# A change to a kernel

A Trainium2 kernel in raw Bass. Each change is traced through the code before it is run; then its result is given, and at the end why.

## The inputs

From the reference program:

~~~python
kernel_name = 'mk_seq_preln_d2_jaxref_r4_711fb6'
~~~

The reference program's inputs, by name, type and shape:

~~~text
L0_attn_x: float32 [4, 1024, 256]
L0_attn_W_attn: float32 [256, 768]
L0_attn_b_attn: float32 [768]
L0_attn_W_proj: float32 [256, 256]
L0_attn_b_proj: float32 [256]
L0_ffn_wqkv: float32 [2, 256, 1536]
L0_ffn_q_scale: float32 [2, 64]
L0_ffn_k_scale: float32 [2, 64]
L0_ffn_wo: float32 [2, 512, 256]
L0_ffn_ln_g: float32 [2, 256]
L0_ffn_ln_b: float32 [2, 256]
L0_ffn_w1: float32 [2, 256, 1364]
L0_ffn_b1: float32 [2, 1364]
L0_ffn_w2: float32 [2, 682, 256]
L0_ffn_b2: float32 [2, 256]
L1_attn_W_in: float32 [256, 1024]
L1_attn_conv_w: float32 [4, 512]
L1_attn_conv_b: float32 [512]
L1_attn_W_x: float32 [512, 48]
L1_attn_W_dt: float32 [16, 512]
L1_attn_b_dt: float32 [512]
L1_attn_A_log: float32 [512, 16]
L1_attn_D: float32 [512]
L1_attn_W_out: float32 [512, 256]
L1_ffn_w_router: float32 [256, 32]
L1_ffn_w_gate: float32 [32, 256, 256]
L1_ffn_w_up: float32 [32, 256, 256]
L1_ffn_w_down: float32 [32, 256, 256]
~~~

## The kernel

This version passes the check below. Parts that the changes do not touch are left out, as marked.

~~~python
from contextlib import ExitStack
from itertools import accumulate
import numpy as np
import concourse.bass as bass
from concourse import mybir
from concourse.alu_op_type import AluOpType as ALU
ACT = mybir.ActivationFunctionType
AX = mybir.AxisListType
F32 = mybir.dt.float32
BF16 = mybir.dt.bfloat16
I32 = mybir.dt.int32
U32 = mybir.dt.uint32
P = 128
SEQS, SEQ, DIM = 4, 1024, 256
TOKENS = SEQS * SEQ
TILES = TOKENS // P
CHUNK = 512
CHUNKS = TOKENS // CHUNK
CT = CHUNK // P
KD = DIM // P
EPS = 1e-5
HEADS, HD = 16, 16
GROUPS = 4
GH = HEADS // GROUPS
GW = GH * HD
NEG = -1e30
class Count:
    def __init__(self, sem, n, unroll=2, ahead=2):
        self.sem, self.n, self.unroll, self.ahead = sem, n, unroll, ahead
# ... lines 30 to 35 left out
class Transfers:
    def __init__(self, even, odd, n):
        self.sems, self.n = (even, odd), 16 * n
    def prime(self, eng):
        for sem in self.sems:
            eng.sem_inc(sem, self.n)
    def done(self, i, u, k=None):
        return self.sems[u], i * self.n + (self.n + (self.n if k is None else 16 * k))
    def before(self, i, u):
        return self.sems[u], i * self.n + self.n
class Pool_:
# ... lines 47 to 52 left out
    def sb(self, name, shape, dt=F32):
        return self.ctx.enter_context(self.nc.sbuf_tensor(f"{self.tag}_{name}", shape, dt))
    def ps(self, name, shape, dt=F32):
        return self.ctx.enter_context(self.nc.psum_tensor(f"{self.tag}_{name}", shape, dt))
    def sem(self, name):
        self.sems.append(self.nc.alloc_semaphore(f"{self.tag}_{name}"))
        return self.sems[-1]
    def transfers(self, name, n=1):
        return Transfers(self.sem(name + "_even"), self.sem(name + "_odd"), n)
    def count(self, name, n, unroll=2, ahead=2):
# ... lines 63 to 82 left out
def start_of(eng, i, u, size, n=2):
# ... lines 84 to 94 left out
        self.sp, self.passed = sp, passed
    def wait_ge(self, sem, value):
        self.sp.wait_ge(sem, value)
        self.sp.sem_inc(self.passed, 1)
class Norm:
# ... lines 100 to 125 left out
    def normalise(self, nc, out, x, u, t):
        return nc.vector.tensor_scalar(out, x, self.mean_var[:, u, t, 0:1], self.rstd[:, u, t:t + 1],
                                       ALU.subtract, ALU.mult)
def phase_qkv(nc, T):
    with ExitStack() as ctx:
        a = Pool_(nc, ctx, "A")
        K = CHUNKS
        PER_SEQ = SEQ // CHUNK
# ... lines 134 to 146 left out
        parts = a.sb("parts", [P, 2, 3, 4, CHUNK], BF16)
# ... lines 148 to 160 left out
        turned = a.sem("turned")
# ... lines 162 to 169 left out
        qk_stored = [a.sem(f"qk_stored_{u}") for u in range(2)]
        v_stored = [a.sem(f"v_stored_{u}") for u in range(2)]
        block = ctx.enter_context(nc.Block())
        def reached(eng, sem, value):
            if value > 0:
                eng.wait_ge(sem, value)
        @block.sync
        def _(sp):
# ... lines 178 to 181 left out
            def store(c):
                u, seq, at = c % 2, c // PER_SEQ, c % PER_SEQ * CHUNK
                sp.wait_ge(v_ready, 2 * c + 2)
                for g in range(GROUPS):
                    row = seq * GROUPS * SEQ + g * SEQ + at
                    sp.dma_start(T["v"][row:row + CHUNK, :].rearrange("(t p) d -> p t d", p=P),
                                 v[:, u, :, g * GW:(g + 1) * GW]).then_inc(v_stored[u], 16)
# ... lines 189 to 197 stand in the diff
            load(2)
            for c in range(K):
                if c + 3 < K:
# ... lines 201 to 207 stand in the diff
            nc.gpsimd.memset(power[:, :], -0.5).then_inc(power_ready, 1)
# ... lines 209 to 213 left out
                nc.gpsimd.tensor_tensor(rstd[:, c % 2, :], spread[:, :], power[:, :], ALU.pow).then_inc(rstd_ready, 1)
# ... lines 215 to 221 stand in the diff
                                        ).then_inc(third_ready, 1)
# ... lines 223 to 229 left out
        def _(dve):
# ... lines 231 to 239 left out
            def normalise(c):
                dve.wait_ge(rstd_ready, c + 1)
                reached(dve, turned, c - 1)
                for t in range(CT):
                    last = nc.vector.tensor_scalar(xn[:, c % 2, t, :], x[:, c % 3, t, :], mean_var[:, c % 2, t, 0:1],
                                                   rstd[:, c % 2, t:t + 1], ALU.subtract, ALU.mult)
                last.then_inc(xn_ready, 1)
            def rests(c, ms):
                u = c % 2
                reached(dve, third_ready, c - 1)
                for m in ms:
                    dve.wait_ge(first_ready, 4 * c + m + 1)
                    nc.vector.scalar_tensor_tensor(rest[:, u, m, :], p_qk[:, m, :], bias_qk[:, m:m + 1],
                                                   parts[:, u, 0, m, :], ALU.add, ALU.subtract).then_inc(rest_ready, 1)
# ... lines 254 to 275 left out
        def _(act):
            act.dma_start(w[:, :, :], T["w_attn"].rearrange("(k p) n -> p k n", p=P)).then_inc(w_loaded, 16)
            act.dma_start(bias_qk[:, :], T["b_attn"][0:2 * DIM].rearrange("(m p) -> p m", p=P)).then_inc(bias_loaded, 16)
            act.dma_start(bias_v[:, :], T["b_attn"][2 * DIM:3 * DIM].rearrange("(a n) -> a n", a=1)
                          .broadcast_to([P, DIM])).then_inc(bias_loaded, 16)
            def put_xT(c):
                act.wait_ge(turned, c + 1)
                reached(act, v_product, 2 * (c - 1))
                nc.scalar.copy(xT[:, c % 2, :, :], pT[:, :, :]).then_inc(xT_ready, 1)
            put_xT(0)
# ... lines 286 to 292 stand in the diff
                                         ).then_inc(first_ready, 1)
# ... lines 294 to 296 left out
        def _(pe):
            def turn(c):
# ... lines 299 to 304 left out
                last.then_inc(turned, 1)
# ... lines 306 to 325 left out
            for c in range(K):
                project_qk(c)
# ... lines 328 to 333 stand in the diff
    bf16 = mybir.dt.np(BF16)
    q_rows = np.zeros((4, GH, SEQ), bf16)
    q_rows[0] = q_rows[3] = 1.0
    k_rows = np.zeros((GROUPS, 4, GH, SEQ), np.float32)
    k_rows[:, 1:3] = 1.0
# ... lines 339 to 345 stand in the diff
    spread = np.zeros((P, P), np.float32)
    for h in range(GH):
        spread[32 * h + 16, 32 * h:32 * h + 32] = 1.0
    seqs = lambda t: np.ascontiguousarray(np.concatenate([t] * SEQS), np.float32)
    return {"q_rows": q_rows, "k_rows": seqs(k_rows.reshape(GROUPS * 4, GH, SEQ)).astype(bf16),
            "centre": seqs(centre.reshape(GROUPS, 32)),
            "key_bias": seqs(key_bias), "future": np.stack([future, future.T.copy()]), "spread": spread}
def phase_attention(nc, T, local):
    with ExitStack() as ctx:
# ... lines 355 to 369 stand in the diff
            for e in range(NE):
                if e == TURN and g + 1 < NG:
                    stream += [("turn", g + 1, 0), ("turn", g + 1, 1)]
# ... lines 373 to 382 stand in the diff
        future = a.sb("future", [P, 2, P])
        future_b = a.sb("future_b", [P, 2, P], BF16)
        q = a.sb("q", [P, SETS, GH, SEQ], BF16)
        k = a.sb("k", [P, SETS, GH, SEQ], BF16)
        v_raw = a.sb("v_raw", [P, SETS, QB, GW])
# ... lines 388 to 396 stand in the diff
        zt = a.sb("zt", [P, 2, 512])
# ... lines 398 to 402 left out
        yT = a.sb("yT", [P, 2, KD, SEQ])
# ... lines 404 to 406 left out
        stats = a.sb("stats", [P, 2, 6])
# ... lines 408 to 416 stand in the diff
        v_ready = a.sem("v_ready")
        scored = a.sem("scored")
        maxed = a.sem("maxed")
        shift_ready = a.sem("shift_ready")
        q_shifted = a.sem("q_shifted")
        scored_T = a.sem("scored_T")
        exped = a.sem("exped")
        weighted = a.sem("weighted")
        taken = a.sem("taken")
# ... lines 426 to 438 left out
        z_stored = [a.sem(f"z_stored_{b}") for b in range(2)]
# ... lines 440 to 461 stand in the diff
            return STEPS * (f // 2) + (FIRST if f % 2 == 0 else STEPS)
        max_use, unit_use = {}, {}
# ... lines 464 to 474 stand in the diff
            return 4 * unit[0] + unit[1]
        @block.sync
        def _(sp):
# ... lines 478 to 490 stand in the diff
                sem = loaded[u]
                sp.dma_start(v_raw[:, u, :, :], T["v"][g * SEQ:(g + 1) * SEQ, :].rearrange("(t p) d -> p t d", p=P)
                             ).then_inc(sem, 16)
                sp.dma_start(centre[:, u, :], T["centre"][g:g + 1, :].broadcast_to([P, QB * GH])).then_inc(sem, 16)
                sp.dma_start(key_bias[:, u, :, :].rearrange("p a b -> p (a b)"), T["key_bias"][g * P:(g + 1) * P, :]
                             ).then_inc(sem, 16)
            def load(g):
# ... lines 498 to 517 stand in the diff
                sp.wait_ge(yn_ready, f + 1)
                if i >= 2:
                    sp.wait_ge(scored, unit_use[i - 2, 3] + 1)
                for h in range(GH):
                    at = g % 2 * GW + HD * h
                    sp.dma_start(yT[at:at + HD, i % 2, g % GROUPS // 2, 512 * (f % 2):512 * (f % 2) + 512],
                                 yn[32 * h:32 * h + HD, f % 2, :]).then_inc(stored[f % 2], 16)
# ... lines 525 to 535 left out
                             ).then_inc(z_stored[c % 2], 16)
# ... lines 537 to 543 stand in the diff
            for g in range(NG):
                if g + 3 < NG:
# ... lines 546 to 566 left out
            for b in range(2):
                sp.wait_ge(stored[b], 64 * NG)
                sp.wait_ge(x1_stored[b], 16 * SEQS)
                sp.wait_ge(z_stored[b], 16 * SEQS)
            sp.wait_ge(first_row, 16)
# ... lines 572 to 577 stand in the diff
            def values(g):
                u = g % SETS
# ... lines 580 to 606 left out
            for g in range(NG):
# ... lines 608 to 620 left out
                if g == NG - 1:
                    add_bias(2 * SEQS - 1)
                divide(2 * g + 1)
            for unit in tail_units:
# ... lines 625 to 666 stand in the diff
# ... lines 667 to 669 left out
            def add(unit):
                i, j = unit
                n, use, c = order_of(unit), unit_use[unit], 2 * i + j // 2
# ... lines 673 to 679 stand in the diff
                    last = nc.vector.bn_stats(stats[:, t, :], part[:, t, :])
                last.then_inc(stats_ready, 1)
                dve.wait_ge(stats_ready, n + 1)
                for t in range(2):
                    last = nc.vector.bn_aggr(mean_var[:, n % 2, t, :], stats[:, t, :])
                last.then_inc(var_ready, 1)
            def normalise(unit):
                i, j = unit
                n, c = order_of(unit), 2 * i + j // 2
                dve.wait_ge(rstd_ready, n + 1)
                reached(dve, z_stored[c % 2], 16 * (c // 2))
                for t in range(2):
                    at = j % 2 * 2 + t
                    last = nc.vector.tensor_scalar(z[:, c % 2, at, :], x[:, c % 2, at, :], mean_var[:, n % 2, t, 0:1],
                                                   rstd[:, n % 2, t:t + 1], ALU.subtract, ALU.mult)
                last.then_inc(z_ready, 1)
# ... lines 696 to 715 stand in the diff
            for unit in tail_units:
                add(unit)
            for unit in tail_units:
# ... lines 719 to 737 stand in the diff
                if at == 0:
                    act.wait_ge(loaded[g % SETS], loaded_by(g))
                x = NE * g + at
                reached(act, weighted, (x - PROBS) // GH + 1)
                nc.scalar.activation(probs[:, x % PROBS, skip:512], p_exp[:, n % SCORES, skip:512], ACT.Exp,
                                     bias=key_bias[:, g % SETS, kb - 4 * Q + 4, h:h + 1], scale=0.25
                                     ).then_inc(exped, 1)
        @block.tensor
        def _(pe):
            pe.wait_ge(cast, 1)
# ... lines 748 to 788 stand in the diff
                Q, kb, h = exp_units[e]
                u = g % SETS
                skip = width(Q, kb)
# ... lines 792 to 800 stand in the diff
                last.then_inc(scored_T, 1)
            def weigh(g, step):
                Q, kb, _ = exp_units[GH * step]
                u = g % SETS
                skip = width(Q, kb)
# ... lines 806 to 816 stand in the diff
            for n in range(NM):
                score(n)
            for n, (kind, g, at) in enumerate(stream):
                if kind == "turn":
# ... lines 821 to 833 stand in the diff
LH, LD, WIN = 8, 64, 128
INNER = LH * LD
HALF_D = LD // 2
def rope_tables():
    half = np.arange(0, LD, 2).astype(np.float32)
# ... lines 839 to 844 left out
    rows = [cos * scale, cos * scale, -sin * scale, sin * scale, cos / scale, cos / scale, -sin / scale, sin / scale]
    table = np.concatenate(rows, 1).astype(np.float32)
    own = np.where(np.arange(P)[None] > np.arange(P)[:, None], NEG, 0.0)
    before = np.where(np.arange(P)[None] < np.arange(P)[:, None], NEG, 0.0)
# ... lines 849 to 854 left out
def phase_window(nc, T, layer, local, feed):
    with ExitStack() as ctx:
        a = Pool_(nc, ctx, f"D{layer}")
        BLOCKS = SEQ // P
        PAIRS = LH // 2
        ident, band, wqkv, wo, factor, rope = local.ident, local.band, local.wqkv, local.wo, local.factor, local.rope
        base, before = local.base, local.before
# ... lines 862 to 884 left out
        yT = a.sb("yT", [P, PAIRS, P])
# ... lines 886 to 900 left out
        squared = [a.sem(f"squared_{n}") for n in "qk"]
        norm_ready = [a.sem(f"norm_ready_{n}") for n in "qk"]
        inverse_ready = a.sem("inverse_ready")
        rq_ready = a.sem("rq_ready")
        ab_ready = [a.sem(f"ab_ready_{n}") for n in "qk"]
# ... lines 906 to 913 left out
        exped = a.sem("exped")
# ... lines 915 to 929 left out
        def reached(eng, sem, value):
            if value > 0:
                eng.wait_ge(sem, value)
# ... lines 933 to 990 left out
        def _(dve):
# ... lines 992 to 994 left out
            def rotate(i, m):
                lo, hi = slice(0, HALF_D), slice(HALF_D, LD)
                src = p_qk[:, m, :].rearrange("p (h d) -> p h d", h=LH)
# ... lines 998 to 1018 left out
            def maxima(i):
# ... lines 1020 to 1169 left out
            def score(i):
                pe.wait_ge(qkT_ready, i + 1)
                reached(pe, yT_ready, i)
                for n in range(2):
                    for m in range(4 * n, 4 * n + 4):
                        strip = slice(LD * (m % 2), LD * (m % 2) + LD)
                        last = nc.tensor.matmul(scores[:, place[m], :, :].rearrange("p a b -> p (a b)"),
                                                qkT[strip, 0, m // 2, i % 2, :],
                                                qkT[strip, 1, m // 2, :, :].rearrange("p a b -> p (a b)"),
                                                start=True, stop=True)
                    last.then_inc(scored, 1)
# ... lines 1181 to 1238 left out
FM = -(-HID // P)
FW = [min(P, HID - m * P) for m in range(FM)]
def phase_feed_forward(nc, T, layer, last_layer, feed, local):
    with ExitStack() as ctx:
        a = Pool_(nc, ctx, f"E{layer}")
        src, dst = T["z1"], T["x2"] if last_layer else T["z"]
        off = 0 if last_layer else 1
        full = (FM - 1) * P
        REST, HALF = HID - full, CHUNK // 2
        ident, w1, w2, gain, shift, b1, b2 = feed.ident, feed.w1, feed.w2, feed.gain, feed.shift, feed.b1, feed.b2
# ... lines 1249 to 1268 left out
        cleared = a.sem("cleared")
# ... lines 1270 to 1275 left out
        turned = a.sem("turned")
# ... lines 1277 to 1284 left out
        def reached(eng, sem, value):
            if value > 0:
                eng.wait_ge(sem, value)
# ... lines 1288 to 1347 left out
            def normalise(i):
                u = i % 2
                dve.wait_ge(rstd_ready, i + 1)
                reached(dve, turned, i - 1)
                for t in range(CT):
                    last = nc.vector.tensor_scalar(hn[:, u, t, :], h[:, u, t, :], mean_var[:, u, t, 0:1],
                                                   rstd[:, u, t:t + 1], ALU.subtract, ALU.mult)
                last.then_inc(hn_ready, 1)
# ... lines 1356 to 1460 left out
NS, RANK = 16, DIM // 16
TAPS = 4
def phase_front(nc, T):
    with ExitStack() as ctx:
        a = Pool_(nc, ctx, "F")
        K = CHUNKS
# ... lines 1467 to 1469 left out
        USES = 2 * XT + len(ON_PE)
# ... lines 1471 to 1507 left out
        cleared = a.sem("cleared")
# ... lines 1509 to 1515 left out
        turned = a.sem("turned")
# ... lines 1517 to 1542 left out
        def reached(eng, sem, value):
            if value > 0:
                eng.wait_ge(sem, value)
# ... lines 1546 to 1666 left out
            def normalise(k):
                u = k % 2
                dve.wait_ge(rstd_ready, k + 1)
                reached(dve, turned, KD * k)
                for t in range(CT):
                    last = nc.vector.tensor_scalar(xn[:, t, :], x[:, u, t, :], mean_var[:, u, t, 0:1],
                                                   rstd[:, u, t:t + 1], ALU.subtract, ALU.mult)
                last.then_inc(xn_ready, 1)
# ... lines 1675 to 1820 left out
            def project(k, j):
                n = USES * k + j
                pe.wait_ge(xT_ready, KD * (k + 1))
                read_out(pe, n - BANKS)
                for c in range(KD):
                    last = nc.tensor.matmul(p_o[:, n % BANKS, :], w[:, c, j * P:(j + 1) * P], xT[:, k % 2, c, :],
                                            start=c == 0, stop=c == KD - 1)
                last.then_inc(made, 1)
# ... lines 1829 to 1886 left out
        units = [(g, s) for g in range(len(tiles)) for s in range(NS)]
# ... lines 1888 to 1893 left out
        before = {c: list(accumulate((k == c for k in kind), initial=0)) for c in "TDP"}
# ... lines 1895 to 1901 left out
        skip = a.sb("skip", [P, XT])
# ... lines 1903 to 1915 left out
        part = a.sb("part", [P, 3, SEQ])
# ... lines 1917 to 1934 left out
        turned = a.sem("turned")
# ... lines 1936 to 1939 left out
        def reached(eng, sem, value):
            if value > 0:
                eng.wait_ge(sem, value)
# ... lines 1943 to 2156 left out
            def add(n, src, done):
                g, s = units[n]
                skip_term(g)
                for c in range(2):
                    last = nc.tensor.matmul(p_y[:, c, :], minus[:, :], src[:, c * CHUNK:(c + 1) * CHUNK],
                                            start=False, stop=s == NS - 1)
                last.then_inc(done, 1)
# ... lines 2164 to 2185 left out
SLOTS = EXPERTS * CAPACITY
ROW = 2 * DIM + 2
def phase_moe(nc, T):
    with ExitStack() as ctx:
        a = Pool_(nc, ctx, "I")
        K, XB, RING, XE, YR = CHUNKS, 4, 12, 8, 4
        QUAD, HR = 4, 8
        QUADS = EXPERTS // QUAD
        SUM, GATE, TOKEN = slice(DIM, 2 * DIM), 2 * DIM, 2 * DIM + 1
        REST = CAPACITY - P
# ... lines 2196 to 2211 left out
        row = a.sb("row", [P, XB, CT, ROW])
# ... lines 2213 to 2266 left out
        turned = a.sem("turned")
# ... lines 2268 to 2292 left out
        def reached(eng, sem, value):
            if value > 0:
                eng.wait_ge(sem, value)
# ... lines 2296 to 2403 left out
            def normalise(c):
                dve.wait_ge(rstd_ready, c + 1)
                reached(dve, scattered[c % XB], 16 * CT * (c // XB))
                reached(dve, base_ready, c - XB + 1)
                reached(dve, sum_stored[c % XB], 16 * (c // XB))
                for t in range(CT):
                    last = nc.vector.tensor_scalar(row[:, c % XB, t, 0:DIM], x3[:, c % 2, t, :], mean_var[:, c % 2, t, 0:1],
                                                   rstd[:, c % 2, t:t + 1], ALU.subtract, ALU.mult)
                last.then_inc(xt_ready, 1)
# ... lines 2413 to 2528 left out
            def load_rows(e):
                b, at = e % XE, e * CAPACITY
                reached(act, xe_turned, e - XE + 1)
                if e >= XE:
                    act.wait_ge(y_ready, y_use(e - XE) + 1)
                reached(act, tokens_ready, e - XE + 1)
                act.dma_start(xe[:, b, :], T["slots_x"][at:at + P, :]).then_inc(xe_loaded[b], 16)
# ... lines 2536 to 2576 left out
            def project(c):
                u = c % 2
                pe.wait_ge(yg_loaded[u], 16 * (c // 2 + 1))
                reached(pe, x3_ready, c - 1)
                for t in range(CT):
                    for k in range(XT):
                        last = nc.tensor.matmul(p_out[:, u, t, :], ygT[:, u, k, t * P:(t + 1) * P], w[:, k, :],
                                                start=k == 0, stop=k == XT - 1)
                last.then_inc(product, 1)
# ... lines 2586 to 2708 left out
        sb = lambda name, shape: ctx.enter_context(nc.sbuf_tensor(f"LA_{name}", shape, F32))
# ... lines 2710 to 2716 left out
        self.before = sb("before", [P, 4, P])
# ... lines 2718 to 2750 left out
        sb = lambda name, shape: ctx.enter_context(nc.sbuf_tensor(f"FA_{name}", shape, F32))
# ... lines 2752 to 2755 left out
        self.shift = sb("shift", [P, KD])
# ... lines 2757 to 2767 left out
        u, tok, src = i % 2, i * CHUNK, T["z1"]
# ... lines 2769 to 2780 left out
        one = lambda ap: ap.rearrange("(p m) -> p m", m=1)
# ... lines 2782 to 2818 left out
    arrays, T = {}, {}
# ... lines 2820 to 2823 left out
        T[name] = nc.dram_tensor(f"in_{name}", a.shape, mybir.dt.from_np(a.dtype), kind="ExternalInput").ap()
    for name, shape in _BETWEEN.items():
        T[name] = nc.dram_tensor(f"between_{name}", shape, F32, kind="Internal").ap()
    for name in ("q_parts", "k_parts"):
        T[name] = nc.dram_tensor(f"between_{name}", (3 * SEQS * DIM, SEQ), BF16, kind="Internal").ap()
# ... lines 2829 to 2832 left out
~~~

## The check

Each version is built for the chip and then run in the instruction-level simulator with its race detector on. The run must end, and the outputs must be finite and agree with the reference within bounds. A version can fail by a data race, a semaphore race, a deadlock, NaN or inf, wrong values, a read of memory that it has not written, or a refusal by the build. The simulator fills memory that was never written with NaN and refuses most reads of bytes that still belong to an earlier tile. The race detector takes semaphore waits and drains, with what follows from them, as order. Queue order serves between TensorE's matmuls and transposes, except in the row-tile case below; on another engine it does not order a compute instruction's write after an earlier compute instruction's read, whatever the distance. It also counts as data races, when nothing orders them, two engines on one PSUM bank and 32-partition quadrant, reads included; two matmuls from different row tiles of one tiling mode into one bank and quadrant; and two Pool instructions in which different Q7 cores both read or both write the same 16 partitions, the cores being counted from each operand's start partition. A wait on an engine's compute instruction covers its earlier compute instructions. Most reads of SBUF or PSUM bytes last written under another tensor's name are refused, padding included.

## Change 1, to the kernel above

~~~diff
--- before.py
+++ after.py
@@ -189,9 +189,11 @@
                 for part, ready in enumerate((first_ready, second_ready, third_ready)):
                     sp.wait_ge(ready, 4 * (c + 1) if part == 0 else c + 1)
                     for n, name in enumerate(("q_parts", "k_parts")):
-                        row = seq * DIM + part * SEQS * DIM
-                        sp.dma_start(T[name][row:row + DIM, at:at + CHUNK].rearrange("(m p) t -> p m t", p=P),
-                                     parts[:, u, part, 2 * n:2 * n + 2, :]).then_inc(qk_stored[u], 16)
+                        kept = 2 - part if n else part
+                        for m in range(KD):
+                            row = (seq * KD + m) * 3 * P
+                            rows = T[name][row:row + 3 * P, at:at + CHUNK].rearrange("(h n d) t -> n h d t", n=3, d=HD)
+                            sp.dma_start(rows[kept], parts[:, u, part, 2 * n + m, :]).then_inc(qk_stored[u], 16)
             load(0)
             sp.dma_start(ident[:, :], T["ident"][:, :]).then_inc(ident_loaded, 16)
             load(1)
@@ -201,7 +203,7 @@
                     load(c + 3)
                 store(c)
             for u in range(2):
-                sp.wait_ge(qk_stored[u], 96 * K // 2)
+                sp.wait_ge(qk_stored[u], 192 * K // 2)
                 sp.wait_ge(v_stored[u], 16 * GROUPS * K // 2)
         @block.gpsimd
         def _(pool):
@@ -215,7 +217,7 @@
             def split(c):
                 u = c % 2
                 pool.wait_ge(rest_ready, 4 * (c + 1))
-                reached(pool, qk_stored[u], 96 * (c // 2))
+                reached(pool, qk_stored[u], 192 * (c // 2))
                 nc.gpsimd.tensor_copy(parts[:, u, 1, :, :], rest[:, u, :, :]).then_inc(second_ready, 1)
                 pool.wait_ge(second_ready, c + 1)
                 nc.gpsimd.tensor_tensor(parts[:, u, 2, :, :], rest[:, u, :, :], parts[:, u, 1, :, :], ALU.subtract
@@ -286,7 +288,7 @@
             act.wait_ge(bias_loaded, 32)
             for c in range(K):
                 u = c % 2
-                reached(act, qk_stored[u], 96 * (c // 2))
+                reached(act, qk_stored[u], 192 * (c // 2))
                 for m in range(4):
                     act.wait_ge(qk_product, 4 * c + m + 1)
                     nc.scalar.activation(parts[:, u, 0, m, :], p_qk[:, m, :], ACT.Identity, bias=bias_qk[:, m:m + 1]
@@ -328,6 +330,7 @@
                 if c + 1 < K:
                     turn(c + 1)
                 project_v(c)
+QB_ORDER = [1, 3, 2, 6, 5, 7, 0, 4]
 def attention_tables():
     slope = 0.5 ** np.arange(1, HEADS + 1)
     j = np.arange(SEQ)
@@ -339,7 +342,7 @@
     k_rows[:, 0] = (4 * slope[:, None] * (j - j % 8)).reshape(GROUPS, GH, SEQ)
     k_rows[:, 3] = (4 * slope[:, None] * (j % 8)).reshape(GROUPS, GH, SEQ)
     middle = 512 * (np.arange(8) // 4) + 256
-    centre = (4 * middle[:, None] * slope.reshape(GROUPS, 1, GH)).reshape(GROUPS, 1, 32)
+    centre = (4 * middle[QB_ORDER] * slope.reshape(GROUPS, GH, 1)).reshape(GROUPS, 1, 32)
     key = np.arange(P)[:, None] + 128 * (np.arange(8) - 4)[None] - 256
     key_bias = (key[None, :, :, None] * slope.reshape(GROUPS, 1, 1, GH)).reshape(GROUPS * P, 32)
     future = np.where(np.arange(P)[None] > np.arange(P)[:, None], NEG, 0.0).astype(np.float32)
@@ -355,15 +358,31 @@
         a = Pool_(nc, ctx, "B")
         QB = SEQ // P
         NG = SEQS * GROUPS
-        max_units = [(qb, kc, h) for qb in range(QB) for kc in range(1 + qb // 4) for h in range(GH)]
+        position = [QB_ORDER.index(qb) for qb in range(QB)]
+        FIRST_BANK, LAST_BANK = [(1, 0, 1), (3, 0, 3)], [(5, 4, 1), (7, 4, 3)]
+        SLOTS_M, DIAGONAL = 9, 3
+        def off(qb, pair):
+            return [(qb, 0, 4)], SLOTS_M * position[qb] + 4, pair
+        early_off = [(FIRST_BANK, 8, pair) for pair in range(2)]
+        late_off = ([off(qb, pair) for qb in range(4, QB) for pair in range(2)]
+                    + [([(2, 0, 2), (6, 4, 2)], SLOTS_M * position[2] + 7, pair) for pair in range(2)]
+                    + [(LAST_BANK, SLOTS_M * position[5] + 8, pair) for pair in range(2)])
+        max_units = [(1, 3), early_off[0], (2, 0), early_off[1], late_off[0], (6, 5), (7, 4), *late_off[1:]]
+        EARLY = 4
         exp_units = [(Q, kb, h) for Q in range(2) for kb in range(4 * Q + 4) for h in range(GH)]
         NM, NE = len(max_units), len(exp_units)
         STEPS = NE // GH
         FIRST = 4
-        LEAD, TURN = 16, 36
+        LEAD, TURN = 7, 32
         SCORES, PROBS = 3, 12
         SETS = 4
-        KR = 100
+        MAIN = 3 * HD + 4
+        BESIDE = [0, 2, 3, 4, 5, 7, 9, 11, 13, 15, 16, 17, 18]
+        main_rows = [slice(0, MAIN), slice(64, 64 + MAIN)]
+        all_rows = [slice(0, 6 * HD + 4), slice(0, 64 + MAIN)]
+        shift_at = [3 * HD, 64 + 3 * HD]
+        part_row = [[HD * n + (4 if n >= 3 else 0) for n in range(6)], [64, 64 + HD, 64 + 2 * HD, HD, 2 * HD, 3 * HD]]
+        Q_PARTS, K_PARTS = [(0, 1, 0), (1, 2, 0), (3, 3, 0)], [(0, 2, 1), (2, 1, 2), (3, 3, 0)]
         stream = [("turn", 0, 0), ("turn", 0, 1)]
         place = {}
         for g in range(NG):
@@ -373,10 +392,10 @@
                 place[g, e] = len(stream)
                 stream.append(("exp", g, e))
         turned = {g: n for n, (kind, g, half) in enumerate(stream) if kind == "turn" and half == 1}
-        GROUP_OF = {0: (3, 38), 1: (3, 43), 2: (4, 34), 3: (4, 40)}
-        added_at = {(4 * i + back, e): (i, j) for i in range(SEQS) for j, (back, e) in GROUP_OF.items()
+        GROUP_OF = {0: (3, 9), 1: (3, 10), 2: (4, 8), 3: (4, 10)}
+        added_at = {(4 * i + back, step): (i, j) for i in range(SEQS) for j, (back, step) in GROUP_OF.items()
                     if 4 * i + back < NG}
-        normal_at = {(g, e + 3): unit for (g, e), unit in added_at.items()}
+        normal_at = {(g, step + 1): unit for (g, step), unit in added_at.items()}
         tail_units = [(SEQS - 1, 2), (SEQS - 1, 3)]
         ident = a.sb("ident", [P, P])
         ident_b = a.sb("ident_b", [P, P], BF16)
@@ -388,9 +407,9 @@
         v = a.sb("v", [P, SETS, QB, GH, 32])
         centre = a.sb("centre", [P, SETS, QB * GH])
         key_bias = a.sb("key_bias", [P, SETS, 8, GH])
-        part_max = a.sb("part_max", [P, 2, 2, QB, GH])
-        row_max = a.sb("row_max", [P, QB * GH])
-        minus_max = a.sb("minus_max", [P, QB, GH])
+        part_max = a.sb("part_max", [P, 2, GH, QB * SLOTS_M])
+        row_max = a.sb("row_max", [P, GH * QB])
+        minus_max = a.sb("minus_max", [P, GH, QB])
         shift = a.sb("shift", [P, 2, QB, P], BF16)
         shift_rows = a.sb("shift_rows", [P, 2, 2, 512], BF16)
         probs = a.sb("probs", [P, PROBS, 512])
@@ -408,9 +427,10 @@
         mean_var = a.sb("mean_var", [P, 2, 2, 2])
         spread = a.sb("spread", [P, 2, 2])
         rstd = a.sb("rstd", [P, 2, 2])
-        p_max = a.ps("p_max", [P, 3, 512])
+        p_max = a.ps("p_max", [P, 2, 2, 512])
         p_exp = a.ps("p_exp", [P, SCORES, 512])
-        p_acc = a.ps("p_acc", [P, 2, 512])
+        p_acc = a.ps("p_acc", [P, 512])
+        cleared = [a.sem(f"cleared_{x}") for x in "qk"]
         fixed = a.sem("fixed")
         cast = a.sem("cast")
         loaded = [a.sem(f"loaded_{b}") for b in range(SETS)]
@@ -440,22 +460,37 @@
         first_row = a.sem("first_row")
         first_half = a.sem("first_half")
         second_half = a.sem("second_half")
-        LOADED = 16 * 17
+        LOADED = 16 * 19
         block = ctx.enter_context(nc.Block())
         def reached(eng, sem, value):
             if value > 0:
                 eng.wait_ge(sem, value)
         def loaded_by(g):
             return LOADED * (g // SETS) + (LOADED if g % SETS else 48)
-        def part_rows(g, part):
-            at = g * GW + part * SEQS * DIM
-            return slice(at, at + GW)
-        def max_target(g, e):
-            at = NE * g + e + 1
-            return min(NG * NM, NM + at + min(LEAD, at * LEAD // NE))
-        def beside(g, e):
-            before = max_target(g, e - 1) if e else (max_target(g - 1, NE - 1) if g else NM)
-            return range(before, max_target(g, e))
+        def load_parts(eng, x, u, name, g, parts, cols, sem):
+            for side in range(2):
+                at = (g * GH + 2 * side) * 3 * HD
+                heads = T[name][at:at + 6 * HD, cols].rearrange("(h r) t -> r h t", h=2)
+                for n, count, part in parts:
+                    row = part_row[side][n]
+                    eng.dma_start(x[row:row + HD * count, u, 2 * side:2 * side + 2, cols],
+                                  heads[HD * part:HD * (part + count), :, :]).then_inc(sem, 16)
+        def load_rows(eng, x, u, src, sem):
+            for side in range(2):
+                row = shift_at[side]
+                eng.dma_start(x[row:row + 4, u, 2 * side:2 * side + 2, :], src[:, 2 * side:2 * side + 2, :]).then_inc(sem, 16)
+        def move_shift(eng, g):
+            for h in range(GH):
+                row = shift_at[h // 2]
+                eng.dma_start(q[row:row + 4, g % SETS, h, :],
+                              shift_rows[32 * h:32 * h + 4, g % 2, :, :].rearrange("p a b -> p (a b)")
+                              ).then_inc(q_shifted, 16)
+        def max_target(g, step):
+            lead = LEAD if g else min(LEAD, (step + 1) * LEAD // 10)
+            return min(NG * NM, NM * (g + 1) + BESIDE[step + 1] + lead)
+        def beside(g, step):
+            before = max_target(g, step - 1) if step else (max_target(g - 1, STEPS - 1) if g else NM)
+            return range(before, max_target(g, step))
         def width(Q, kb):
             return max(0, kb - 4 * Q) * P
         def steps_done(f):
@@ -464,11 +499,11 @@
         for n in range(NM):
             max_use[n] = n
         for g in range(NG):
-            for e in range(NE):
-                for n in beside(g, e):
+            for step in range(STEPS):
+                for n in beside(g, step):
                     max_use[n] = len(max_use) + len(unit_use)
-                if (g, e) in added_at:
-                    unit_use[added_at[g, e]] = len(max_use) + len(unit_use)
+                if (g, step) in added_at:
+                    unit_use[added_at[g, step]] = len(max_use) + len(unit_use)
         for unit in tail_units:
             unit_use[unit] = len(max_use) + len(unit_use)
         def order_of(unit):
@@ -478,13 +513,9 @@
             for dst, src in ((ident[:, :], T["ident"][:, :]), (future[:, :, :], T["future"].rearrange("a p n -> p a n"))):
                 sp.dma_start(dst, src).then_inc(fixed, 16)
             def load_first():
-                for half, done in ((0, first_half), (1, second_half)):
-                    cols = slice(512 * half, 512 * half + 512)
-                    for n, part in enumerate((0, 0, 1, 1, 0, 2)):
-                        sp.dma_start(q[HD * n:HD * n + HD, 0, :, cols], T["q_parts"][part_rows(0, part), cols]
-                                     .rearrange("(h d) t -> d h t", h=GH)).then_inc(done, 16)
-                    if half == 0:
-                        sp.dma_start(q[96:KR, 0, :, :], T["q_rows"]).then_inc(done, 16)
+                load_parts(sp, q, 0, "q_parts", 0, Q_PARTS, slice(0, 512), first_half)
+                load_rows(sp, q, 0, T["q_rows"], first_half)
+                load_parts(sp, q, 0, "q_parts", 0, Q_PARTS, slice(512, 1024), second_half)
                 values(0)
             def values(g):
                 u = g % SETS
@@ -498,20 +529,14 @@
                 u = g % SETS
                 sem = loaded[u]
                 reached(sp, weighted, STEPS * (g - 3))
-                for n, (q_part, k_part) in enumerate(((0, 0), (0, 1), (1, 0), (1, 1), (0, 2), (2, 0))):
-                    for x, name, part in ((q, "q_parts", q_part), (k, "k_parts", k_part)):
-                        at = g * GW + part * SEQS * DIM
-                        sp.dma_start(x[HD * n:HD * n + HD, u, :, :], T[name][at:at + GW, :]
-                                     .rearrange("(h d) t -> d h t", h=GH)).then_inc(sem, 16)
-                sp.dma_start(k[96:KR, u, :, :], T["k_rows"][4 * g:4 * g + 4, :, :]).then_inc(sem, 16)
-                sp.dma_start(q[96:KR, u, :, :], T["q_rows"]).then_inc(sem, 16)
+                for x, name, parts, rows in ((q, "q_parts", Q_PARTS, T["q_rows"]),
+                                             (k, "k_parts", K_PARTS, T["k_rows"][4 * g:4 * g + 4, :, :])):
+                    load_parts(sp, x, u, name, g, parts, slice(0, SEQ), sem)
+                    load_rows(sp, x, u, rows, sem)
                 values(g)
             def put_shift(g):
                 sp.wait_ge(exped, turned[g] + 1)
-                for h in range(GH):
-                    sp.dma_start(q[96:KR, g % SETS, h, :],
-                                 shift_rows[32 * h:32 * h + 4, g % 2, :, :].rearrange("p a b -> p (a b)")
-                                 ).then_inc(q_shifted, 16)
+                move_shift(sp, g)
             def store(f):
                 g = f // 2
                 i = g // GROUPS
@@ -537,7 +562,6 @@
             load_first()
             load(1)
             load(2)
-            put_shift(0)
             sp.dma_start(w[:, :, :], T["w_proj"].rearrange("(k p) n -> p k n", p=P)).then_inc(w_loaded, 16)
             sp.dma_start(bias[:, :], T["b_proj"].rearrange("(a n) -> a n", a=1).broadcast_to([P, DIM])).then_inc(w_loaded, 16)
             sp.dma_start(T["z"][0:1, :], T["zeros"][0:1, :]).then_inc(first_row, 16)
@@ -572,6 +596,7 @@
         @block.gpsimd
         def _(pool):
             nc.gpsimd.memset(v[:, :, :, :, HD:32], 0.0)
+            nc.gpsimd.memset(k[0:HD, :, 2:4, :], 0.0).then_inc(cleared[1], 1)
             pool.drain()
             nc.gpsimd.memset(v[:, :, :, :, HD:HD + 1], 1.0)
             pool.drain()
@@ -625,42 +650,52 @@
                 inverse(unit)
         @block.vector
         def _(dve):
+            nc.vector.memset(q[0:HD, :, 2:4, :], 0.0).then_inc(cleared[0], 1)
             dve.wait_ge(fixed, 32)
             nc.vector.tensor_copy(ident_b[:, :], ident[:, :])
             nc.vector.memset(shift[:, :, :, :], 0.0)
-            nc.vector.memset(part_max[:, :, 1, :, :], 4.0 * NEG)
+            nc.vector.memset(part_max[:, :, :, :], 4.0 * NEG)
             nc.vector.tensor_copy(future_b[:, :, :], future[:, :, :]).then_inc(cast, 1)
             dve.drain()
             def maxima(n):
                 g, at = divmod(n, NM)
-                qb, kc, h = max_units[at]
                 use = max_use[n]
+                pair = p_max[:, use % 2, :, :]
                 dve.wait_ge(scored, use + 1)
-                keys = min(512, (qb + 1) * P - 512 * kc)
-                nc.vector.reduce_max(part_max[:, g % 2, kc, qb, h:h + 1], p_max[:, use % 3, 0:keys],
-                                     AX.X).then_inc(maxed, 1)
+                if len(max_units[at]) == 2:
+                    one, two = (position[qb] for qb in max_units[at])
+                    out = (part_max[:, g % 2, :, :].rearrange("p h (b s) -> p h b s", s=SLOTS_M)
+                           [:, :, one:two + 1:two - one, DIAGONAL])
+                    nc.vector.tensor_reduce(out, pair.rearrange("p s (h b n) -> p (s h) b n", h=2, b=2), AX.X, ALU.max
+                                            ).then_inc(maxed, 1)
+                else:
+                    _, at_slot, heads = max_units[at]
+                    nc.vector.tensor_reduce(part_max[:, g % 2, heads::2, at_slot:at_slot + 4],
+                                            pair.rearrange("p s (b n) -> p s b n", b=4), AX.X, ALU.max
+                                            ).then_inc(maxed, 1)
                 if at == NM - 1:
                     shifts(g)
             def shifts(g):
                 u = g % 2
                 dve.drain()
                 dve.wait_ge(loaded[g % SETS], loaded_by(g))
-                nc.vector.tensor_tensor(row_max[:, :], part_max[:, u, 0, :, :].rearrange("p a b -> p (a b)"),
-                                        part_max[:, u, 1, :, :].rearrange("p a b -> p (a b)"), ALU.max)
+                nc.vector.tensor_reduce(row_max[:, :], part_max[:, u, :, :].rearrange("p h (b s) -> p (h b) s", s=SLOTS_M),
+                                        AX.X, ALU.max)
                 dve.drain()
-                nc.vector.tensor_tensor(minus_max[:, :, :], centre[:, g % SETS, :].rearrange("p (a b) -> p a b", a=QB),
-                                        row_max[:, :].rearrange("p (a b) -> p a b", a=QB), ALU.subtract)
+                nc.vector.tensor_tensor(minus_max[:, :, :].rearrange("p h b -> p (h b)"), centre[:, g % SETS, :],
+                                        row_max[:, :], ALU.subtract)
                 dve.drain()
                 if g >= 2:
                     dve.wait_ge(scored_T, turned[g - 2] + 1)
-                nc.vector.tensor_copy(shift[:, u, :, 1::32], minus_max[:, :, :])
+                by_row = minus_max[:, :, :].rearrange("p h b -> p b h")
+                nc.vector.tensor_copy(shift[:, u, :, 1::32], by_row)
                 dve.drain()
-                nc.vector.tensor_tensor(shift[:, u, :, 2::32], minus_max[:, :, :], shift[:, u, :, 1::32],
+                nc.vector.tensor_tensor(shift[:, u, :, 2::32], by_row, shift[:, u, :, 1::32],
                                         ALU.subtract).then_inc(shift_ready, 1)
             def take(f):
                 dve.wait_ge(weighted, steps_done(f))
                 reached(dve, zn_ready, f - 1)
-                nc.vector.transpose(zt[:, f % 2, :], p_acc[:, f % 2, :]).then_inc(taken, 1)
+                nc.vector.transpose(zt[:, f % 2, :], p_acc[:, :]).then_inc(taken, 1)
                 dve.drain()
                 nc.vector.reciprocal(inv[:, f % 2, :], zt[:, f % 2, HD::32]).then_inc(inv_ready, 1)
             def give(f):
@@ -673,7 +708,7 @@
                 part = x[:, c % 2, j % 2 * 2:j % 2 * 2 + 2, :]
                 dve.wait_ge(scored, use + 1)
                 dve.wait_ge(biased, c + 1)
-                nc.vector.tensor_tensor(part, p_max[:, use % 3, :].rearrange("p (t d) -> p t d", t=2), part, ALU.add
+                nc.vector.tensor_tensor(part, p_max[:, use % 2, 0, :].rearrange("p (t d) -> p t d", t=2), part, ALU.add
                                         ).then_inc(maxed, 1)
                 dve.drain().then_inc(x1_ready, 1)
                 for t in range(2):
@@ -696,20 +731,23 @@
             for n in range(NM):
                 maxima(n)
             for g in range(NG):
-                for e in range(NE):
-                    for m in beside(g, e):
+                for step in range(STEPS):
+                    units = list(beside(g, step))
+                    for m in units[:1]:
                         maxima(m)
-                    if (g, e) in added_at:
-                        add(added_at[g, e])
-                    if (g, e) in normal_at:
-                        normalise(normal_at[g, e])
-                    if e == 6 and g:
+                    if step == 0 and g:
                         take(2 * g - 1)
-                    if e == 11 and g:
+                    if step == FIRST:
+                        take(2 * g)
+                    for m in units[1:]:
+                        maxima(m)
+                    if (g, step) in added_at:
+                        add(added_at[g, step])
+                    if (g, step) in normal_at:
+                        normalise(normal_at[g, step])
+                    if step == 2 and g:
                         give(2 * g - 1)
-                    if e == 4 * FIRST + 6:
-                        take(2 * g)
-                    if e == 4 * FIRST + 11:
+                    if step == FIRST + 2:
                         give(2 * g)
             take(2 * NG - 1)
             give(2 * NG - 1)
@@ -719,19 +757,18 @@
                 normalise(unit)
         @block.scalar
         def _(act):
-            for half, done in ((0, first_half), (1, second_half)):
-                cols = slice(512 * half, 512 * half + 512)
-                for n, part in enumerate((0, 1, 0, 1, 2, 0)):
-                    act.dma_start(k[HD * n:HD * n + HD, 0, :, cols], T["k_parts"][part_rows(0, part), cols]
-                                  .rearrange("(h d) t -> d h t", h=GH)).then_inc(done, 16)
-                if half == 0:
-                    act.dma_start(k[96:KR, 0, :, :], T["k_rows"][0:4, :, :]).then_inc(done, 16)
+            load_parts(act, k, 0, "k_parts", 0, K_PARTS, slice(0, 512), first_half)
+            load_rows(act, k, 0, T["k_rows"][0:4, :, :], first_half)
+            load_parts(act, k, 0, "k_parts", 0, K_PARTS, slice(512, 1024), second_half)
             for n, (kind, g, at) in enumerate(stream):
                 act.wait_ge(scored_T, n + 1)
                 if kind == "turn":
                     if g >= 2:
                         act.wait_ge(q_shifted, 64 * (g - 1))
                     nc.scalar.copy(shift_rows[:, g % 2, at, :], p_exp[:, n % SCORES, :]).then_inc(exped, 1)
+                    if g == 0 and at == 1:
+                        act.wait_ge(exped, turned[0] + 1)
+                        move_shift(act, 0)
                     continue
                 Q, kb, h = exp_units[at]
                 skip = width(Q, kb)
@@ -748,41 +785,48 @@
             pe.wait_ge(fixed, 32)
             def score(n):
                 g, at = divmod(n, NM)
-                qb, kc, h = max_units[at]
-                u = g % SETS
-                keys = min(512, (qb + 1) * P - 512 * kc)
-                own = kc == qb // 4
+                u, use = g % SETS, max_use[n]
+                pair = p_max[:, use % 2, :, :]
                 if at == 0 and g:
                     pe.wait_ge(loaded[u], loaded_by(g))
                 if n == 0:
-                    pe.wait_ge(first_half, 16 * 14)
-                if g == 0 and qb == QB // 2 and kc == 0 and h == 0:
+                    pe.wait_ge(first_half, 16 * 16)
+                if n == EARLY:
                     pe.wait_ge(second_half, 16 * 12)
-                use = max_use[n]
-                reached(pe, maxed, use - 2)
-                last = nc.tensor.matmul(p_max[:, use % 3, 0:keys], q[0:KR, u, h, qb * P:(qb + 1) * P],
-                                        k[0:KR, u, h, 512 * kc:512 * kc + keys], start=True, stop=not own)
-                if own:
-                    last = nc.tensor.matmul(p_max[:, use % 3, keys - P:keys], ident_b[:, :], future_b[:, 0, :],
-                                            start=False, stop=True)
+                reached(pe, maxed, use - 1)
+                if len(max_units[at]) == 2:
+                    for side in range(2):
+                        nc.tensor.matmul(pair[:, side, :].rearrange("p (b n) -> p b n", b=4), ident_b[:, :],
+                                         future_b[:, 0:1, :].broadcast_to([P, 4, P]), start=True, stop=False)
+                    segments = [(qb, qb, 1, (2 * h + b) * P, h, False) for h in range(2) for b, qb in enumerate(max_units[at])]
+                else:
+                    runs, _, heads = max_units[at]
+                    starts = accumulate((count for _, _, count in runs), initial=0)
+                    segments = [(qb, kb, count, to * P, heads, True) for (qb, kb, count), to in zip(runs, starts)]
+                for qb, kb, count, to, h, alone in segments:
+                    for side in range(2):
+                        rows = main_rows[side]
+                        last = nc.tensor.matmul(pair[:, side, to:to + count * P], q[rows, u, 2 * side + h, qb * P:(qb + 1) * P],
+                                                k[rows, u, 2 * side + h, kb * P:(kb + count) * P], start=alone, stop=alone or (h, qb) == (1, max_units[at][1]),
+                                                tile_position=(64 * side, 0))
                 last.then_inc(scored, 1)
             def project(unit):
                 i, j = unit
                 use = unit_use[unit]
                 pe.wait_ge(w_loaded, 32)
                 pe.wait_ge(stored[j // 2], 64 * GROUPS * (i + 1))
-                reached(pe, maxed, use - 2)
+                reached(pe, maxed, use - 1)
                 for t in range(2):
                     at = (2 * j + t) * P
                     for c in range(KD):
-                        last = nc.tensor.matmul(p_max[:, use % 3, t * DIM:(t + 1) * DIM], yT[:, i % 2, c, at:at + P], w[:, c, :],
+                        last = nc.tensor.matmul(p_max[:, use % 2, 0, t * DIM:(t + 1) * DIM], yT[:, i % 2, c, at:at + P], w[:, c, :],
                                                 start=c == 0, stop=c == KD - 1)
                 last.then_inc(scored, 1)
             def turn(n, g, half):
                 pe.wait_ge(shift_ready, g + 1)
                 reached(pe, exped, n - SCORES + 1)
                 for t in range(4):
-                    last = nc.tensor.matmul(p_exp[:, n % SCORES, t * P:(t + 1) * P], shift[:, g % 2, 4 * half + t, :],
+                    last = nc.tensor.matmul(p_exp[:, n % SCORES, t * P:(t + 1) * P], shift[:, g % 2, position[4 * half + t], :],
                                             ident_b[:, :], start=True, stop=True)
                 last.then_inc(scored_T, 1)
             def score_T(n, g, e):
@@ -792,9 +836,13 @@
                 own = kb >= 4 * Q
                 if e == 0:
                     pe.wait_ge(q_shifted, 64 * (g + 1))
+                    if g == 0:
+                        for sem in cleared:
+                            pe.wait_ge(sem, 1)
+                rows = all_rows[h // 2]
                 reached(pe, exped, n - SCORES + 1)
-                last = nc.tensor.matmul(p_exp[:, n % SCORES, skip:512], k[0:KR, u, h, kb * P:(kb + 1) * P],
-                                        q[0:KR, u, h, 512 * Q + skip:512 * Q + 512], start=True, stop=not own)
+                last = nc.tensor.matmul(p_exp[:, n % SCORES, skip:512], k[rows, u, h, kb * P:(kb + 1) * P],
+                                        q[rows, u, h, 512 * Q + skip:512 * Q + 512], start=True, stop=not own)
                 if own:
                     last = nc.tensor.matmul(p_exp[:, n % SCORES, skip:skip + P], ident_b[:, :], future_b[:, 1, :],
                                             start=False, stop=True)
@@ -806,11 +854,11 @@
                 if step == 0:
                     pe.wait_ge(v_ready, g + 1)
                 if kb == 0:
-                    reached(pe, taken, 2 * g + Q - 1)
+                    reached(pe, taken, 2 * g + Q)
                 pe.wait_ge(exped, place[g, GH * step + GH - 1] + 1)
                 for h in range(GH):
                     x = NE * g + GH * step + h
-                    last = nc.tensor.matmul(p_acc[32 * h:32 * h + 32, Q, skip:512], v[:, u, kb, h, :],
+                    last = nc.tensor.matmul(p_acc[32 * h:32 * h + 32, skip:512], v[:, u, kb, h, :],
                                             probs[:, x % PROBS, skip:512], start=kb == 0, stop=kb == 4 * Q + 3,
                                             tile_position=(0, 32 * h))
                 last.then_inc(weighted, 1)
@@ -821,13 +869,16 @@
                     turn(n, g, at)
                     continue
                 score_T(n, g, at)
-                if at % GH == GH - 2 and (g or at >= GH):
-                    back = STEPS * g + at // GH - 1
+                if at % GH < GH - 1:
+                    continue
+                step = at // GH
+                for m in beside(g, step):
+                    score(m)
+                if g or step:
+                    back = STEPS * g + step - 1
                     weigh(back // STEPS, back % STEPS)
-                for m in beside(g, at):
-                    score(m)
-                if (g, at) in added_at:
-                    project(added_at[g, at])
+                if (g, step) in added_at:
+                    project(added_at[g, step])
             weigh(NG - 1, STEPS - 1)
             for unit in tail_units:
                 project(unit)
~~~

### Trace

1. The hunks in order.
 - Phase A `store`: `q_parts`/`k_parts` become head-major in DRAM, with four DMAs per part. The `qk_stored` thresholds go from 96 to 192 in three places.
 - Tables: `QB_ORDER`, and `centre` reordered to (head, position).
 - Attention plan: `max_units`, `BESIDE`, `LEAD`, `TURN`, row maps, `GROUP_OF` in steps.
 - Buffers: `part_max` is [P,2,4,72]; `row_max` and `minus_max` become head-major; `p_max` takes 4 banks and `p_acc` 1; `cleared` is new.
 - Loads: `LOADED`, `load_parts`, `load_rows`; `move_shift` for group 0 moves to ACT.
 - Pool and DVE memsets clear rows 0..15 of heads 2,3.
 - DVE: `maxima`, `shifts`, `take`, `add` and the loop. PE: `score`, `project`, `turn`, `score_T`, `weigh` and the loop.

2. Phase A counts. Each part issues 2 names x 2 `m` = 4 DMAs, and three parts give 12 x 16 = 192, which is every new threshold. The final wait is 192*8//2 = 768, for four chunks per parity. The row base (seq*2+m)*384 equals (seq*16+8m)*48, so each head owns 48 rows, and the last base plus 384 is 3072 = 3*4*256. The DRAM side has shape [8,16,512] and the SBUF side [128,512]: both hold 65536 elements in the order (h d) t. Does a DMA need equal dims? The Trainium skill's DMA page chooses k from each pattern's own slowest dim, which leaves room for differing splits. Whether the builder compares shapes is not printed, so this remains a small risk.

3. Parts. q keeps positions 0,1,2 = q0,q1,q2; k keeps them reversed, k2,k1,k0. `Q_PARTS` fills n=0..5 with q0,q0,q1,q0,q1,q2. `K_PARTS` fills k1,k0,k0,k2,k1,k0. The products are q0k1, q0k0, q1k0, q0k2, q1k1, q2k0, the same six terms. Side 0 uses rows 0..47, shift 48..51, then 52..99. Side 1 uses 64..111, shift 112..115, then 16..63. `all_rows` is 0..99 and 0..115, so rows 0..15 of heads 2,3 are the only bytes no load writes.

4. Who writes those? `memset(q[0:HD, :, 2:4, :], 0.0).then_inc(cleared[0], 1)` on DVE and the matching k memset on Pool, over all sets. The first `score_T` waits on both. `score` reads 0..51 for heads 0,1 and 64..115 for heads 2,3, never the cleared rows. Loads to heads 2,3 start at row 16, so no bytes overlap the memsets.

5. Load counts. `load` has (6+2)*2+3 = 19 DMAs, matching `LOADED`. `first_half` gets 8 from SP and 8 from ACT = 16; `second_half` gets 6+6 = 12. Units 0..3 are (1,3), two `FIRST_BANK` units and (2,0), all within columns 0..511; unit 4 waits on `second_half`.

6. Slots. Positions: 1→0, 3→1, 2→2, 6→3, 5→4, 7→5, 0→6, 4→7. The diagonal slices 0:2:1, 2:7:4, 3:5:1 and 5:8:2 choose the right pairs. `FIRST_BANK` at 8 reaches slot 8 of qb 1 and slots 0..2 of qb 3. Start 25 reaches slots 7,8 of qb 2 and 0,1 of qb 6. Start 44 reaches slot 8 of qb 5 and 0..2 of qb 7. Slots 4..7 take keys 0..511 for qb 4..7. Every causal block is covered, none collides, and unused slots hold 4*NEG. All 512 columns of each reduced bank are written. `centre`, `row_max` and `minus_max` agree on (h, position), and `turn` indexes by `position`.

7. PSUM. 4+3+1 = 8 banks. In `score`, side 0 writes bank `pair[:,0]` and side 1 `pair[:,1]`, so do two row tiles ever meet in one bank? `tile_position=(64 * side, 0)` goes with `pair[:, side, ...]` always, and the mask and `project` matmuls span all rows, another mode. The mask starts the whole bank, then four segments accumulate onto disjoint columns; the skill's PSUM page has a matmul without `first_mm` adding where bits are set, so one start suffices. The off-diagonal units use start=True on disjoint columns with nothing accumulated afterwards.

8. Ring of two. `use % 2` with `reached(pe, maxed, use - 1)` requires uses 0..use-2 read: exact. `p_acc` has one slot, and `weigh` at kb 0 needs `taken` ≥ 2g+Q, meaning every earlier f has been taken.

9. Does that single slot deadlock? NM = 4+1+2+11 = 18, STEPS = 12. For g=0 the lead runs 0,1,2,2,3,4,4,5,6,7,7,7, so targets beyond the first 18 are 2,4,6,7,10,13,15,18,21,23,24,25. Step 4 has three units. PE's third needs the first one's maxima; DVE runs `units[:1]` before `take(0)`, so PE proceeds to `weigh` step 3, `weighted` reaches 4, and `take` ends. Weigh step 4 follows in step 5 with `taken` ≥ 1. For g≥1, step 0 has two units and `take(2g-1)` awaits 12g, issued after those two scores: it closes likewise. At g=15 `beside` is empty and slices handle it.

10. Turn timing. `TURN` 32 precedes step 8. For g=0 step 7 targets exactly 18+18 = 36 units, so shifts(1) can run; for g≥1 step 6 already reaches 18. Leading units of g+2 touch `part_max[g%2]` only after shifts(g), which has drains. `shifts` waits on `scored_T` for the shift buffer.

11. `move_shift(act, 0)` waits `exped` ≥ 2, after PE's `scored_T` for the turn, hence after every group-0 score of those q rows. `q_shifted` still gains 64 per group; SP's group 1 waits on a turn issued after PE's wait for 64, so counts cannot mix.

12. Adds. Order changes to add j1 before normalise j0. `mean_var[:, n % 2]` and `rstd` have two slots, and add n+2 comes after normalise n. `stats` is reused behind `dve.drain().then_inc(x1_ready, 1)`. `project` at steps 9,10 follows `give(2g)` at 6; at 8,10 it follows `give(2g-1)` at 2. PE and DVE assign uses in the same order: units, then project. Pool and SP loop bodies are left out, so their order is taken as unchanged.

13. DVE writes in `maxima` are drained before `shifts` reads them; each step within it is drained again. The `tensor_reduce` inputs have at most three free dims and read one PSUM tensor, which the skill's limit permits. SBUF growth is under 2 KiB.

14. Forecast. No certain fault was found. The riskiest new access is the accumulation from two row tiles after a full-array mask matmul, closed by one bank per side. The residue is the unequal DMA shapes of step 2 and the unprinted loops; a pass is expected.

Verdict before the run: it passes the check (chance of passing: 73 in 100).

### Result

The version passed the check. It also gave the right result on a Trainium2 chip.

## Why change 1 passed

A near version deadlocked:

~~~text
DeadlockException: Deadlock detected!
simulate(): machine quiescent with 10 timeline(s) still parked — deadlock:
  Core 0: PE waits for DVE, DVE waits for PE.
  Core 0: PE is stuck at I-5793 (EventSemaphore, just before kernel.py:829): B_shift_ready (Sem116) is 1 and must be >= 2. DVE I-1951 (TensorTensor, kernel.py:693) would add 1, but comes 8 instructions after I-1942, where DVE is stuck; 14 more instructions would add to it.
  Core 0: DVE is stuck at I-1942 (TensorReduce, kernel.py:673): B_scored (Sem114) is 35 and must be >= 36. PE I-5820 (Matmult, kernel.py:809) would add 1, but comes 21 instructions after I-5793, where PE is stuck; 268 more instructions would add to it.
[cut]
~~~

From that version to this one:

~~~diff
--- before.py
+++ after.py
@@ -487,5 +487,5 @@
                               ).then_inc(q_shifted, 16)
         def max_target(g, step):
-            lead = LEAD if g else min(LEAD, (step + 1) * LEAD // STEPS)
+            lead = LEAD if g else min(LEAD, (step + 1) * LEAD // 10)
             return min(NG * NM, NM * (g + 1) + BESIDE[step + 1] + lead)
         def beside(g, step):
~~~

The place that could most easily break is the first turn of group 1. `if e == TURN and g + 1 < NG` with TURN = 32 puts it ahead of step 8. There PE runs `pe.wait_ge(shift_ready, g + 1)`, so it needs 2. DVE raises `shift_ready` to 2 only in `shifts(1)`, after the maxima of group 1's last unit, the 36th score. PE must therefore have issued 18 + 18 scores in the initial loop and steps 0 to 7.

The line that ensures it is `lead = LEAD if g else min(LEAD, (step + 1) * LEAD // 10)`. At step 7 it gives 8*7//10 = 5, and BESIDE[8] = 13, so the target is 18 + 18 = 36. For later groups the lead is 7, and step 6 already reaches 11 + 7 = 18.

The near version divided by STEPS = 12. Step 7 then had lead 4 and target 35. Its message shows this: `B_scored` is 35 and must be >= 36 at DVE's TensorReduce, while PE is stuck with `B_shift_ready` at 1 needing 2, before the Matmult that would add the 36th. The rule, from the code and the message, is that a wait cannot be met by work queued behind it on the waiting engine. The passing version also gave the right result on a chip; no chip result is given for the near version.

The trace in hindsight. Step 10 decided it: "step 7 targets exactly 18+18 = 36 units" is the margin the near version lacked, 35 against 36. Step 9's target list 2,4,6,7,10,13,15,18,21,23,24,25 recounts correctly. Step 14 ranked the row-tile accumulation as the riskiest access, while the near run shows the turn's schedule was the tight place. The result settles step 2's doubt: the DMA between [8,16,512] and [128,512] is accepted. Step 2 rested there on an open guess about the builder, and step 12 on Pool and SP loop bodies that are left out; the pass shows no fault in them.

To carry over. When a change re-paces prefetched work on an in-order queue, count for the first group, where the lead is still building, whether every unit that a later wait on that queue depends on is issued before that wait.
